# A change to a kernel

A Trainium2 kernel in Tile for eight cores. Each change is traced through the code before it is run; then its result is given, and at the end why.

## The inputs

From the reference program:

~~~python
kernel_name = 'mk_seq_postln_d1_jaxref_r8_f2b1ae'
~~~

The reference program's inputs, by name, type and shape, before any split over the cores:

~~~text
L0_attn_hidden_states: bfloat16 [2, 512, 512]
L0_attn_w_in: bfloat16 [1284, 512]
L0_attn_conv_w: bfloat16 [768, 4]
L0_attn_conv_b: bfloat16 [768]
L0_attn_A_log: bfloat16 [4]
L0_attn_D: bfloat16 [4]
L0_attn_dt_bias: bfloat16 [4]
L0_attn_w_out: bfloat16 [512, 512]
L0_attn_ln1_w: bfloat16 [512]
L0_attn_ln2_w: bfloat16 [512]
L0_attn_gate_w: bfloat16 [1792, 512]
L0_attn_up_w: bfloat16 [1792, 512]
L0_attn_down_w: bfloat16 [512, 1792]
L0_ffn_w_gate: bfloat16 [1376, 512]
L0_ffn_w_up: bfloat16 [1376, 512]
L0_ffn_w_down: bfloat16 [512, 1376]
~~~

## The kernel

This version passes the check below.

~~~python
import contextlib
import concourse.bass as bass
from concourse import mybir
ALL = ("core_a", "core_b", "hbm")
BF = mybir.dt.bfloat16
F32 = mybir.dt.float32
ACTF = mybir.ActivationFunctionType
OP = mybir.AluOpType
EPS = 1e-5
def input_shard_spec():
    return {
        "L0_attn_hidden_states": ("core_a", None, None),
        "L0_attn_A_log": (("core_b", "hbm"),),
        "L0_attn_D": (("core_b", "hbm"),),
        "L0_attn_dt_bias": (("core_b", "hbm"),),
        "L0_attn_w_out": (ALL, None),
        "L0_attn_gate_w": (ALL, None),
        "L0_attn_up_w": (ALL, None),
        "L0_attn_down_w": (ALL, None),
        "L0_ffn_w_gate": (ALL, None),
        "L0_ffn_w_up": (ALL, None),
        "L0_ffn_w_down": (ALL, None),
    }
def kernel(tc, ins, outs):
    with contextlib.ExitStack() as es:
        _body(es, tc, ins, outs)
def _body(es, tc, ins, outs):
    nc = tc.nc
    V, S, G, PE, SP = nc.vector, nc.scalar, nc.gpsimd, nc.tensor, nc.sync
    es.enter_context(nc.allow_non_contiguous_dma(reason="small parameter vectors"))
    pool = es.enter_context(tc.sbuf_pool(name="sb", bufs=1))
    ps = es.enter_context(tc.psum_pool(name="ps", bufs=8))
    es.enter_context(tc.manual_schedule())
    shared = dict(fdj="q", fq="q", inter="i", sil="s", gs="g", Am="a", fg="a", gu_nat="s", dg="f", finter="f", xh="v", v2="v")
    def sb(shape, dtype, name):
        return pool.tile(shape, dtype, name=name, tag=shared.get(name, name))
    def trp():
        return ps.tile([128, 1024], BF, name="T", tag="mm")
    def mmp():
        return ps.tile([128, 512], F32, name="mm", tag="mm")
    pid_t = PE.partition_id()
    b_t = pid_t // 4
    h_t = pid_t % 4
    hid = ins["L0_attn_hidden_states"]
    w_in = ins["L0_attn_w_in"]
    wo_d = sb([128, 8, 256], BF, "wo_d")
    bx_d = sb([128, 8, 256], BF, "bx_d")
    pieces = [(0, 4), (4, 8), (8, 14)]
    wp_d = [sb([128, 8, 128 * (hi - lo)], BF, f"wp{lo}_d") for lo, hi in pieces]
    wd2 = sb([128, 8, 14 * 64], BF, "wd2")
    fpieces = [(0, 6), (6, 11)]
    wd3 = [sb([128, 8, 128 * (hi - lo)], BF, f"wd3{lo}") for lo, hi in fpieces]
    wd4 = sb([128, 8, 11 * 64], BF, "wd4")
    yr = sb([128, 8, 128], BF, "yr")
    fsr = sb([128, 8, 4], F32, "fsr")
    fin = sb([128, 8, 256], BF, "fin")
    fin2 = sb([128, 8, 256], BF, "fin2")
    xT = sb([128, 4, 512], BF, "xT")
    wTx = sb([128, 4, 256], BF, "wTxb")
    wTc = sb([128, 4, 128], BF, "wTc")
    wTz = sb([128, 4, 128], BF, "wTz")
    SP.dma_start_transpose(out=xT[:, 0:2, :], in_=hid[0, :, 0:256])
    SP.dma_start_transpose(out=xT[:, 2:4, :], in_=hid[0, :, 256:512])
    SP.dma_start_transpose(out=wTx[:], in_=w_in[512:768, :])
    gun = sb([112, 4, 512], BF, "gu_nat")
    pid_s = SP.partition_id()
    h_s = pid_s % 4
    SP.dma_start_transpose(out=wTc[:], in_=w_in[bass.ds(h_s * 128 + 768, 128), :])
    SP.dma_start_transpose(out=wTz[:], in_=w_in[bass.ds(h_s * 128, 128), :])
    won = sb([64, 512], BF, "wo_nat")
    SP.dma_start(out=won[:], in_=ins["L0_attn_w_out"][:, :])
    fgn = sb([86, 4, 512], BF, "fg_nat")
    SP.dma_start(out=fgn[:, 0:2, :], in_=ins["L0_ffn_w_gate"].rearrange("(j p) d -> p j d", p=86))
    SP.dma_start(out=fgn[:, 2:4, :], in_=ins["L0_ffn_w_up"].rearrange("(j p) d -> p j d", p=86))
    fdn = sb([64, 1376], BF, "fd_nat")
    SP.dma_start(out=fdn[:], in_=ins["L0_ffn_w_down"][:, :])
    dn = sb([64, 1792], BF, "d_nat")
    SP.dma_start(out=dn[:], in_=ins["L0_attn_down_w"][:, :])
    x_own = sb([128, 512], BF, "x_own")
    SP.dma_start(out=x_own[:], in_=hid[0, bass.ds(h_s * 128, 128), :])
    ln1 = sb([128, 4], BF, "ln1")
    prm = sb([10, 128], BF, "prm")
    cwr = sb([6, 512], BF, "cwr")
    S.dma_start(out=ln1[:], in_=ins["L0_attn_ln1_w"].rearrange("(k p) -> p k", p=128))
    S.dma_start(out=cwr[:], in_=ins["L0_attn_conv_w"].rearrange("(j p) t -> j (p t)", p=128))
    S.preload_act_table_set("natural_log_exp_and_others")
    hpf = sb([128, 3], F32, "hpf")
    idt = sb([128, 128], BF, "idt")
    V.memset(idt[:], 0.0)
    G.affine_select(out=idt[:], in_=idt[:], compare_op=OP.not_equal, fill=1.0, base=0, pattern=[[-1, 128]], channel_multiplier=1)
    ones = sb([128, 512], BF, "ones")
    V.memset(ones[:], 1.0)
    G.dma_start(out=prm[0:4, :], in_=ins["L0_attn_ln2_w"].rearrange("(k p) -> k p", p=128))
    G.dma_start(out=prm[4:10, :], in_=ins["L0_attn_conv_b"].rearrange("(j p) -> j p", p=128))
    pid_g = G.partition_id()
    h_g = pid_g % 4
    wdt = sb([128, 4], BF, "wdt")
    G.dma_start(out=wdt[:], in_=w_in[bass.ds(h_g + 1280, 1), :].rearrange("o (k p) -> p (o k)", p=128))
    def scalar(i):
        n = ("L0_attn_A_log", "L0_attn_D", "L0_attn_dt_bias")[i]
        G.dma_start(out=hpf[:, i : i + 1], in_=ins[n][:].unsqueeze(0).to_broadcast([128, 1]))
    scalar(2)
    scalar(0)
    scalar(1)
    zero = sb([128, 128], BF, "zero")
    V.memset(zero[:], 0.0)
    neg = sb([128, 128], BF, "neg")
    V.memset(neg[:], 0.0)
    ln1f = sb([128, 4], F32, "ln1f")
    trim = sb([128, 512], BF, "trim")
    G.affine_select(out=trim[:], in_=ones[:], compare_op=OP.is_ge, fill=0.0, base=0, pattern=[[1, 512]], channel_multiplier=-1)
    strict = sb([128, 128], BF, "strict")
    G.affine_select(out=strict[:], in_=ones[:, 0:128], compare_op=OP.is_gt, fill=0.0, base=0, pattern=[[-1, 128]], channel_multiplier=1)
    G.affine_select(out=neg[:], in_=neg[:], compare_op=OP.is_ge, fill=-30000.0, base=0, pattern=[[1, 128]], channel_multiplier=-1)
    onef = sb([128, 128], F32, "onef")
    V.memset(onef[:], 1.0)
    ysrc = sb([128, 8, 128], BF, "ysrc")
    V.memset(ysrc[:], 0.0)
    fsum = sb([128, 4], F32, "fsum")
    V.memset(fsum[:], 0.0)
    epsc = sb([128, 1], F32, "epsc")
    V.memset(epsc[:], EPS)
    c40 = sb([128, 1], F32, "c40")
    V.memset(c40[:], 40.0)
    mhalf = sb([128, 1], F32, "mhalf")
    V.memset(mhalf[:], -0.5)
    pre = sb([128, 515], BF, "pre")
    V.memset(pre[:, 0:3], 0.0)
    xw = sb([128, 4, 515], BF, "xw")
    V.memset(xw[:, :, 0:3], 0.0)
    rsx = sb([128, 515], F32, "rsx")
    V.memset(rsx[:, 0:3], 0.0)
    src3 = [sb([128, 16, 8 * (hi - lo)], BF, f"src3{lo}") for lo, hi in fpieces]
    V.memset(src3[1][:, 12:16, :], 0.0)
    fdq = sb([64, 11, 8, 16], BF, "fdq")
    V.memset(fdq[:, 10, :, :], 192.0)
    pid_v = V.partition_id()
    b_v = pid_v // 4
    h_v = pid_v % 4
    def bcast(dst, src, slot, pat="R p f -> S p R f", **kw):
        mode = kw or dict(repeat=pat)
        inc = cc.remote_dma_broadcast_einops(dst, src, remote_sem=cc.sems[slot], **mode)
        cc.wait_inc(cc.sems[slot], inc, acquire=[dst])
    def flat(t):
        return t[:].rearrange("p m s -> p (m s)")
    def warm(n):
        p = mmp()
        for _ in range(n):
            PE.matmul(p[:], ones[:, 0:128], ones[:], start=True, stop=True)
    warm(8)
    pf = sb([128, 10], F32, "pf")
    ln2f, cbf = pf[:, 0:4], pf[:, 4:10]
    cwf = sb([128, 4, 6], F32, "cwf")
    cwc = sb([128, 4], F32, "cwc")
    cbc = sb([128, 1], F32, "cbc")
    xq = sb([128, 4, 512], BF, "xq")
    def xscale(k):
        V.tensor_scalar(xw[:, k, 3:515], xT[:, k, :], ln1f[:, k : k + 1], None, OP.mult)
    V.tensor_copy(ln1f[:], ln1[:])
    S.activation(xq[:, 0, :], xT[:, 0, :], ACTF.Square)
    V.tensor_tensor(xq[:, 1, :], xT[:, 1, :], xT[:, 1, :], OP.mult)
    xscale(0)
    xscale(1)
    S.activation(xq[:, 2, :], xT[:, 2, :], ACTF.Square)
    S.dma_start(out=gun[:, 0:2, :], in_=ins["L0_attn_gate_w"].rearrange("(j p) d -> p j d", p=112))
    S.dma_start(out=gun[:, 2:4, :], in_=ins["L0_attn_up_w"].rearrange("(j p) d -> p j d", p=112))
    V.tensor_tensor(xq[:, 3, :], xT[:, 3, :], xT[:, 3, :], OP.mult)
    xscale(2)
    xscale(3)
    dg = sb([128, 13, 128], BF, "dg")
    def diag(eng, b):
        for tp in range(4):
            eng.tensor_scalar(dg[:, b * 4 + tp, :], idt[:], cwf[:, tp, b : b + 1] if b < 2 else cwc[:, tp : tp + 1], None, OP.mult)
    cc = es.enter_context(
        tc.collective(
            replica_groups=[list(range(8))],
            shared_outs=[bx_d[:], wo_d[:]] + [w[:] for w in wp_d + wd3] + [wd2[:], wd4[:], yr[:], fsr[:], fin[:], fin2[:]],
            sems=15,
        )
    )
    act = sb([128, 512], BF, "act")
    zs = sb([128, 512], BF, "zs")
    srcP = [sb([128, 16, 8 * (hi - lo)], BF, f"srcP{lo}") for lo, hi in pieces]
    srcO = sb([128, 64, 4], BF, "srcO")
    au = sb([128, 4], F32, "au")
    dt = sb([128, 4], F32, "dt")
    ru = sb([128, 4], F32, "ru")
    aa = sb([128, 4], F32, "aa")
    Am = sb([128, 4, 512], BF, "Am")
    Lm = sb([128, 3, 512], BF, "Lm")
    def proj(w):
        p = mmp()
        for k in range(4):
            PE.matmul(p[:], w[:, k, :], xw[:, k, 3:515], start=k == 0, stop=k == 3)
        return p
    def gutrans(half):
        t = trp()
        for k in range(4):
            for g in range(2):
                o = (k * 2 + g) * 112
                PE.transpose(t[:, o : o + 112], gun[:, 2 * g + half, k * 128 : k * 128 + 128], idt[0:112, 0:112])
        return t
    l2kg = sb([128, 4, 2], F32, "l2kg")
    def guevac(pi, so, t, to, cnt):
        V.tensor_tensor(
            srcP[pi][:].rearrange("p m (s b) -> p s b m", s=8)[:, :, so : so + cnt, :],
            t[:, 0:896].rearrange("p (s b m) -> p s b m", s=8, m=16)[:, :, to : to + cnt, :],
            l2kg[:].rearrange("p k g -> p (k g)").unsqueeze(2).unsqueeze(3).to_broadcast([128, 8, cnt, 16]),
            OP.mult,
        )
    rp = mmp()
    for k in range(4):
        PE.matmul(rp[:], ones[:, 0:128], xq[:, k, :], start=k == 0, stop=k == 3)
    tP = trp()
    for tp in range(4):
        PE.transpose(tP[:, 16 + 6 * tp : 22 + 6 * tp], cwr[:, tp::4], idt[0:6, 0:6])
    PE.transpose(tP[:, 0:10], prm[:], idt[0:10, 0:10])
    V.tensor_copy(cwf[:], tP[:, 16:40].rearrange("p (t j) -> p t j", t=4))
    diag(V, 1)
    diag(V, 0)
    V.tensor_copy(pf[:], tP[:, 0:10])
    cb40 = sb([128, 2], F32, "cb40")
    bxp = mmp()
    for j, o in ((0, 128), (1, 0)):
        for k in range(4):
            PE.matmul(bxp[:, j * 256 : j * 256 + 131], wTx[:, k, o : o + 128], xw[:, k, bass.ds(h_t * 128, 131)], start=k == 0, stop=k == 3)
    dtp = mmp()
    for c in range(4):
        for k in range(4):
            PE.matmul(dtp[:, 4 + c : 5 + c], xq[:, k, c * 128 : c * 128 + 128], ones[:, 0:1], start=k == 0, stop=k == 3)
    for c in range(4):
        for k in range(4):
            PE.matmul(dtp[:, c : c + 1], xw[:, k, c * 128 + 3 : c * 128 + 131], wdt[:, k : k + 1], start=k == 0, stop=k == 3)
    rs4 = sb([128, 4], F32, "rs4")
    S.activation(rsx[:, 3:515], rp[:], ACTF.Ln, bias=epsc[:], scale=1.0 / 512)
    S.activation(rsx[:, 3:515], rsx[:, 3:515], ACTF.Exp, scale=-0.5)
    S.activation(rs4[:], dtp[:, 4:8], ACTF.Ln, bias=epsc[:], scale=1.0 / 512)
    S.activation(rs4[:], rs4[:], ACTF.Exp, scale=-0.5)
    eA = sb([128, 1], F32, "eA")
    S.activation(eA[:], hpf[:, 0:1], ACTF.Exp)
    preo = sb([128, 2, 131], BF, "preo")
    V.tensor_tensor(
        preo[:],
        bxp[:].rearrange("p (j c) -> p j c", j=2)[:, :, 0:131],
        rsx[:, bass.ds(h_v * 128, 131)].unsqueeze(1).to_broadcast([128, 2, 131]),
        OP.mult,
    )
    du = sb([128, 4], F32, "du")
    V.tensor_tensor(du[:], dtp[:, 0:4], rs4[:], OP.mult)
    V.tensor_scalar(ru[:], du[:], hpf[:, 2:3], 0.0, OP.add, OP.max)
    V.tensor_scalar(cb40[:], cbf[:, 0:2], 40.0, None, OP.add)
    V.tensor_copy(cwc[:], cwf[:, :, bass.ds(h_v + 2, 1)])
    S.activation(au[:], du[:], ACTF.Abs, bias=hpf[:, 2:3])
    S.activation(au[:], au[:], ACTF.Exp, scale=-1.0)
    S.activation(au[:], au[:], ACTF.Ln, bias=1.0)
    cvo = mmp()
    for j, b in ((0, 1), (1, 0)):
        for tp in range(4):
            PE.matmul(cvo[:, j * 128 : j * 128 + 128], dg[:, b * 4 + tp, :], preo[:, j, tp : tp + 128], start=tp == 0, stop=tp == 3)
    vb = sb([128, 256], F32, "vb")
    for j, b in ((0, 1), (1, 0)):
        S.activation(vb[:, j * 128 : j * 128 + 128], cvo[:, j * 128 : j * 128 + 128], ACTF.Relu, bias=cb40[:, b : b + 1])
    S.activation(vb[:], vb[:], ACTF.Exp, scale=-1.0, bias=c40[:])
    S.activation(vb[:], vb[:], ACTF.Ln, bias=1.0)
    S.activation(vb[:], vb[:], ACTF.Exp, scale=-1.0)
    V.tensor_tensor(dt[:], au[:], ru[:], OP.add)
    V.tensor_scalar(aa[:], dt[:], eA[:], -1.0, OP.mult, OP.mult)
    for c in range(4):
        V.tensor_scalar(Am[:, c, 0 : 512 - 128 * c], trim[:, 0 : 512 - 128 * c], aa[:, c : c + 1], None, OP.mult)
    V.tensor_copy(cbc[:], cbf[:, bass.ds(h_v + 2, 1)])
    bxo = sb([128, 256], BF, "bxo")
    xao = sb([128, 128], BF, "xao")
    V.scalar_tensor_tensor(xao[:], cvo[:, 128:256], cbf[:, 0:1], vb[:, 128:256], OP.add, OP.mult)
    V.scalar_tensor_tensor(bxo[:, 0:128], cvo[:, 0:128], cbf[:, 1:2], vb[:, 0:128], OP.add, OP.mult)
    tA = gutrans(0)
    pc = proj(wTc)
    tO = trp()
    for k in range(4):
        PE.transpose(tO[:, k * 64 : k * 64 + 64], won[:, k * 128 : k * 128 + 128], idt[0:64, 0:64])
    offs = [(0, 0), (1, 0), (2, 0), (1, 384)]
    segs = [mmp(), mmp(), mmp()]
    for i in range(4):
        n = 512 - 128 * i
        bank, o = offs[i]
        PE.matmul(segs[bank][:, o : o + n], strict[:], Am[:, i, 0:n], start=True, stop=False)
        for j in range(i + 1, 4):
            m = 512 - 128 * j
            PE.matmul(segs[bank][:, o + n - m : o + n], ones[:, 0:128], Am[:, j, 0:m], start=False, stop=False)
        PE.matmul(segs[bank][:, o : o + 128], idt[:], neg[:], start=False, stop=True)
        if i == 0:
            tX = trp()
            PE.transpose(tX[:, 0:128], xao[:], idt[:])
            V.tensor_copy(bxo[:, 128:256], tX[:, 0:128])
            bcast(bx_d[:], bxo[:], 0)
    for bank, n in ((0, 512), (1, 512), (2, 256)):
        S.activation(Lm[:, bank, 0:n], segs[bank][:, 0:n], ACTF.Exp)
    S.preload_act_table_set("silu_and_others")
    G.tensor_scalar(dg[:, 12, :], idt[:], hpf[:, 1:2], None, OP.mult)
    diag(V, 2)
    V.tensor_tensor(pre[:, 3:515], pc[:], rsx[:, 3:515], OP.mult)
    V.tensor_copy(srcO[:].rearrange("p c h -> p h c"), tO[:, 0:256].rearrange("p (h c) -> p h c", h=4))
    bcast(wo_d[:], flat(srcO), 1)
    V.tensor_copy(l2kg[:], ln2f[:].unsqueeze(2).to_broadcast([128, 4, 2]))
    guevac(0, 0, tA, 0, 4)
    bcast(wp_d[0][:], flat(srcP[0]), 2)
    dp = sb([64, 14, 8, 16], BF, "d_perm")
    for q in range(2):
        G.tensor_copy(
            dp[:, 7 * q : 7 * q + 7, :, :].rearrange("p b r m -> p r b m"),
            dn[:].rearrange("p (r b m) -> p r b m", r=8, m=16)[:, :, 7 * q : 7 * q + 7, :],
        )
    guevac(1, 0, tA, 4, 3)
    V.tensor_reduce(fsum[0:86, 0:1], fgn[:, 0:2, :], mybir.AxisListType.XY, OP.add, apply_absolute_value=True)
    cvc = mmp()
    for tp in range(4):
        PE.matmul(cvc[:], dg[:, 8 + tp, :], pre[:, tp : tp + 512], start=tp == 0, stop=tp == 3)
    S.activation(act[:], cvc[:], ACTF.Silu, bias=cbc[:])
    pz = proj(wTz)
    zr = sb([128, 512], F32, "zr")
    V.tensor_tensor(zr[:], pz[:], rsx[:, 3:515], OP.mult)
    S.activation(zs[:], zr[:], ACTF.Silu)
    bx = bx_d[:, bass.ds(b_t * 4, 4), :]
    xg = bx_d[:, bass.ds(pid_g // 4 * 4, 4), :]
    xdt = sb([128, 4, 128], BF, "xdt")
    for c in range(4):
        G.tensor_scalar(xdt[:, c, :], xg[:, c, 128:256], dt[:, c : c + 1], None, OP.mult)
    atts = [mmp(), mmp(), mmp()]
    am = sb([128, 3, 512], BF, "am")
    for i in range(4):
        n = 512 - 128 * i
        bank, o = offs[i]
        PE.matmul(atts[bank][:, o : o + n], bx[:, i, 0:128], act[:, i * 128 : 512], start=True, stop=True)
    for bank, n in ((0, 512), (1, 512), (2, 256)):
        V.tensor_tensor(am[:, bank, 0:n], atts[bank][:, 0:n], Lm[:, bank, 0:n], OP.mult)
    fdj = sb([64, 1376], BF, "fdj")
    S.activation(fdj[:], fdn[:], ACTF.Abs, accum_out=fsum[0:64, 2:3])
    fgj = sb([86, 1024], BF, "fgj")
    S.activation(fgj[:].rearrange("p (j d) -> p j d", j=2), fgn[:, 2:4, :], ACTF.Abs, accum_out=fsum[0:86, 1:2])
    S.preload_act_table_set("natural_log_exp_and_others")
    tB = gutrans(1)
    yp = mmp()
    for c in range(4):
        PE.matmul(yp[:, c * 128 : c * 128 + 128], bx[:, c, 128:256], dg[:, 12, :], start=c == 0, stop=False)
    for i in range(4):
        n = 512 - 128 * i
        bank, o = offs[i]
        PE.matmul(yp[:, 512 - n : 512], xdt[:, i, :], am[:, bank, o : o + n], start=False, stop=i == 3)
    V.tensor_tensor(ysrc[:, bass.ds(b_v * 4, 4), :], yp[:].rearrange("p (c r) -> p c r", c=4), zs[:].rearrange("p (c r) -> p c r", c=4), OP.mult)
    bcast(yr[:], ysrc[:], 3, rearrange="R p S f -> S p R f")
    guevac(1, 3, tB, 0, 1)
    bcast(fsr[:], fsum[:], 5)
    bcast(wp_d[1][:], flat(srcP[1]), 4)
    guevac(2, 0, tB, 1, 6)
    bcast(wp_d[2][:], flat(srcP[2]), 6)
    fst = sb([128, 4], F32, "fst")
    src2 = sb([128, 14 * 64], BF, "src2")
    t = trp()
    for bi in range(14):
        PE.transpose(t[:, bi * 64 : bi * 64 + 64], dp[:, bi, :, :].rearrange("p r m -> p (r m)"), idt[0:64, 0:64])
    S.copy(src2[:], t[:, 0:896])
    bcast(wd2[:, :, 0:448], src2[:, 0:448], 7)
    bcast(wd2[:, :, 448:896], src2[:, 448:896], 8)
    opT = [mmp(), mmp()]
    for p in opT:
        PE.matmul(p[:, 0:256], zero[:], ones[:, 0:256], start=True, stop=False)
    for k in range(4):
        PE.matmul(opT[k // 2][:, k % 2 * 128 : k % 2 * 128 + 128], x_own[:, k * 128 : k * 128 + 128], idt[:], start=False, stop=False)
    warm(3)
    fq = sb([86, 4, 512], BF, "fq")
    def quant(i):
        q = fq[:, 2 * i : 2 * i + 2, :]
        V.tensor_scalar(q, fgn[:, 2 * i : 2 * i + 2, :], finv[0:86, i : i + 1], 192.0, OP.mult, OP.add)
        V.tensor_scalar(q, q, 193.0, 191.0, OP.min, OP.max)
    def fqtrans(g):
        t = trp()
        for k in range(4):
            for m in range(2):
                o = k * 172 + m * 86
                PE.transpose(t[:, o : o + 86], fq[:, 2 * g + m, k * 128 : k * 128 + 128], idt[0:86, 0:86])
        tv = t[:, 0:688].rearrange("p (k c) -> p k c", k=4)
        da, db = (x[:].rearrange("p m (k g b) -> p g k b m", k=4, g=2)[:, g] for x in src3)
        S.activation(da, tv[:, :, 0:96].rearrange("p k (b m) -> p k b m", m=16), ACTF.Copy, bias=-192.0)
        S.activation(db[:, :, 0:4, :], tv[:, :, 96:160].rearrange("p k (b m) -> p k b m", m=16), ACTF.Copy, bias=-192.0)
        S.activation(db[:, :, 4, 0:12], tv[:, :, 160:172], ACTF.Copy, bias=-192.0)
    wov = wo_d[:].rearrange("p r (c h) -> p h (r c)", h=4)
    def ych(h):
        return yr[:, bass.ds(b_t * 4 + h, 1), :].rearrange("p o f -> p (o f)")
    for k in range(4):
        for h in range(4):
            PE.matmul(opT[k // 2][:, k % 2 * 128 : k % 2 * 128 + 128], wov[:, h, k * 128 : k * 128 + 128], ych(h), start=False, stop=h == 3 and k % 2 == 1)
    h1p = [sb([128, 2, 128], BF, "h1a"), sb([128, 2, 128], BF, "h1b")]
    h1k = [h1p[k // 2][:, k % 2, :] for k in range(4)]
    ov = [p[:, 0:256].rearrange("p (k r) -> p k r", k=2) for p in opT]
    sq = sb([128, 4, 128], BF, "sq")
    V.tensor_copy(h1p[0][:], ov[0])
    S.copy(h1p[1][:], ov[1])
    S.activation(sq[:, 0:2, :], ov[0], ACTF.Square)
    S.activation(sq[:, 2:4, :], ov[1], ACTF.Square)
    V.tensor_reduce(fst[:], fsr[:].rearrange("p r f -> p f r"), mybir.AxisListType.X, OP.add)
    ftot = sb([128, 1], F32, "ftot")
    ftt = sb([128, 1], F32, "ftt")
    inter = sb([128, 14, 128], BF, "inter")
    sil = sb([128, 14, 128], BF, "sil")
    gs = sb([128, 14, 128], BF, "gs")
    rsB = sb([128, 129], F32, "rsB")
    rs2 = rsB[:, 128:129]
    wpv = [w[:].rearrange("p r (m s) -> p s (r m)", m=16) for w in wp_d]
    def gu(p, g, lo, hi):
        for bi in range(lo, hi):
            pi = [i for i, (a, b) in enumerate(pieces) if a <= bi < b][0]
            a, b = pieces[pi]
            for k in range(4):
                PE.matmul(p[:, (bi - lo) * 128 : (bi - lo) * 128 + 128], wpv[pi][:, (k * 2 + g) * (b - a) + bi - a, :], h1k[k], start=k == 0, stop=k == 3)
    groups = [(0, 4), (4, 8), (8, 11), (11, 14)]
    xh = sb([128, 512], F32, "xh")
    src4 = sb([128, 11 * 64], BF, "src4")
    for gi, (lo, hi) in enumerate(groups):
        n = (hi - lo) * 128
        pg = mmp()
        gu(pg, 0, lo, hi)
        if gi == 0:
            fsp = mmp()
            PE.matmul(fsp[:, 0:4], onef[:], fst[:], start=True, stop=True)
            ssp = mmp()
            for k in range(4):
                PE.matmul(ssp[:, 0:128], ones[:, 0:128], sq[:, k, :], start=k == 0, stop=k == 3)
            for k in range(4):
                PE.matmul(ssp[:, 128:129], sq[:, k, :], ones[:, 0:1], start=k == 0, stop=k == 3)
            rst = sb([128, 129], F32, "rst")
            S.activation(rst[:], ssp[:, 0:129], ACTF.Ln, bias=epsc[:], scale=1.0 / 512)
            S.activation(rsB[:], rst[:], ACTF.Exp, scale=-0.5)
            S.preload_act_table_set("silu_and_others")
            fsc = sb([128, 4], F32, "fsc")
            V.tensor_scalar(fsc[:], fsp[:, 0:4], 1.0 / (1376 * 512), None, OP.mult)
            finv = sb([128, 4], F32, "finv")
            V.tensor_scalar(finv[:], fsc[:], EPS, None, OP.add)
            V.reciprocal(finv[:], finv[:])
            quant(0)
        pu = mmp()
        gu(pu, 1, lo, hi)
        if gi == 0:
            tH = trp()
            for k in range(4):
                PE.transpose(tH[:, k * 128 : k * 128 + 128], h1k[k], idt[:])
        V.tensor_tensor(gs[:, lo:hi, :], pg[:, 0:n].rearrange("p (b r) -> p b r", r=128), rsB[:, 0:128].unsqueeze(1).to_broadcast([128, hi - lo, 128]), OP.mult)
        S.activation(sil[:, lo:hi, :], gs[:, lo:hi, :], ACTF.Silu)
        if gi == 0:
            V.tensor_tensor(xh[:], tH[:, 0:512], x_own[:], OP.add)
        V.tensor_tensor(inter[:, lo:hi, :], pu[:, 0:n].rearrange("p (b r) -> p b r", r=128), sil[:, lo:hi, :], OP.mult)
        if gi == 0:
            quant(1)
        if gi == 0:
            fqtrans(0)
        if gi == 1:
            fqtrans(1)
            bcast(wd3[0][:], flat(src3[0]), 9)
            bcast(wd3[1][:], flat(src3[1]), 10)
        if gi == 1:
            V.tensor_scalar(ftot[:], fsc[:, 0:1], fsc[:, 1:2], fsc[:, 2:3], OP.mult, OP.mult)
            V.tensor_scalar(ftot[:], ftot[:], 2.0**-18, None, OP.mult)
    fdv = fdn[:].rearrange("p (r c) -> p r c", r=8)
    fd_o = fdq[:, 0:10, :, :].rearrange("p b r m -> p r b m")
    V.tensor_scalar(fd_o, fdv[:, :, 0:160].rearrange("p r (b m) -> p r b m", m=16), finv[0:64, 2:3], 192.0, OP.mult, OP.add)
    V.tensor_scalar(fdq[:, 10, :, 0:12], fdv[:, :, 160:172], finv[0:64, 2:3], 192.0, OP.mult, OP.add)
    V.tensor_scalar(fdq[:], fdq[:], 193.0, 191.0, OP.min, OP.max)
    mp = mmp()
    for bi in range(14):
        PE.matmul(mp[:], inter[:, bi, :], wd2[:, :, bi * 64 : bi * 64 + 64], start=bi == 0, stop=bi == 13)
    t = trp()
    for bi in range(11):
        PE.transpose(t[:, bi * 64 : bi * 64 + 64], fdq[:, bi, :, :].rearrange("p r m -> p (r m)"), idt[0:64, 0:64])
    S.activation(src4[:], t[:, 0:704], ACTF.Copy, bias=-192.0)
    bcast(wd4[:, :, 0:384], src4[:, 0:384], 11)
    bcast(wd4[:, :, 384:704], src4[:, 384:704], 12)
    warm(2)
    v1 = sb([128, 512], F32, "v1")
    vs1 = sb([128, 1], F32, "vs1")
    V.scalar_tensor_tensor(v1[:], mp[:], rs2, xh[:], OP.mult, OP.add, accum_out=vs1[:])
    xc = [sb([128, 256], BF, f"xc{i}") for i in range(2)]
    xcp = [sb([128, 2, 128], BF, f"xcT{i}") for i in range(2)]
    for i in range(2):
        V.tensor_scalar(xc[i][:], v1[:, 256 * i : 256 * i + 256], 512.0, vs1[:], OP.mult, OP.subtract)
    for i in range(2):
        t = trp()
        for k in range(2):
            PE.transpose(t[:, k * 128 : k * 128 + 128], xc[i][:, k * 128 : k * 128 + 128], idt[:])
        (S.copy if i == 0 else V.tensor_copy)(xcp[i][:], t[:, 0:256].rearrange("p (k r) -> p k r", k=2))
    st = sb([128, 6], F32, "st")
    mv = sb([128, 2], F32, "mv")
    ve = sb([128, 1], F32, "ve")
    rsa = sb([128, 1], F32, "rsa")
    V.bn_stats(st[:], v1[:])
    V.bn_aggr(mv[:], st[:])
    V.tensor_scalar(ve[:], mv[:, 1:2], EPS, None, OP.add)
    G.tensor_tensor(rsa[:], ve[:], mhalf[:], OP.pow)
    x2 = sb([128, 512], F32, "x2")
    fgv = [w[:].rearrange("p r (m s) -> p s (r m)", m=16) for w in wd3]
    finter = sb([128, 11, 128], BF, "finter")
    fg = sb([128, 11, 128], BF, "fg")
    for fi, (lo, hi) in enumerate(((0, 3), (3, 6), (6, 9), (9, 11))):
        pg, pu = mmp(), mmp()
        for g, p in ((0, pg), (1, pu)):
            for bi in range(lo, hi):
                for k in range(4):
                    PE.matmul(p[:, (bi - lo) * 128 : (bi - lo) * 128 + 128], fgv[bi // 6][:, (k * 2 + g) * (6 - bi // 6) + bi % 6, :], xcp[k // 2][:, k % 2, :], start=k == 0, stop=k == 3)
        n = (hi - lo) * 128
        S.copy(fg[:, lo:hi, :], pg[:, 0:n])
        V.tensor_tensor(finter[:, lo:hi, :], pu[:, 0:n].rearrange("p (b r) -> p b r", r=128), fg[:, lo:hi, :], OP.mult)
        if fi == 0:
            V.tensor_scalar(x2[:], v1[:], mv[:, 0:1], rsa[:], OP.subtract, OP.mult)
            V.tensor_scalar(ftt[:], ftot[:], rsa[:], rsa[:], OP.mult, OP.mult)
    S.preload_act_table_set("natural_log_exp_and_others")
    fp = mmp()
    for bi in range(11):
        PE.matmul(fp[:], finter[:, bi, :], wd4[:, :, bi * 64 : bi * 64 + 64], start=bi == 0, stop=bi == 10)
    v2 = sb([128, 512], F32, "v2")
    V.scalar_tensor_tensor(v2[:], fp[:], ftt[:], x2[:], OP.mult, OP.add)
    st2 = sb([128, 6], F32, "st2")
    mv2 = sb([128, 2], F32, "mv2")
    rsb = sb([128, 1], F32, "rsb")
    V.bn_stats(st2[:], v2[:])
    V.bn_aggr(mv2[:], st2[:])
    S.activation(rsb[:], mv2[:, 1:2], ACTF.Ln, bias=epsc[:])
    S.activation(rsb[:], rsb[:], ACTF.Exp, scale=-0.5)
    o2 = [sb([128, 256], BF, "o2a"), sb([128, 256], BF, "o2b")]
    for i in range(2):
        V.tensor_scalar(o2[i][:], v2[:, 256 * i : 256 * i + 256], mv2[:, 0:1], rsb[:], OP.subtract, OP.mult)
    bcast(fin[:], o2[0][:], 13)
    bcast(fin2[:], o2[1][:], 14)
    with tc.If(pid_s == 0):
        ov = outs[0][:].flatten_outer_dims().rearrange("(r p) f -> p r f", p=128)
        SP.dma_start(out=ov[:, :, 0:256], in_=fin[:])
        SP.dma_start(out=ov[:, :, 256:512], in_=fin2[:])
~~~

## The check

Each version is built for the chip and then run in the instruction-level simulator with its race detector on. The run must end, and the outputs must be finite and agree with the reference within bounds. A version can fail by a data race, a semaphore race, a deadlock, NaN or inf, wrong values, a read of memory that it has not written, or a refusal by the build. The simulator fills memory that was never written with NaN and refuses most reads of bytes that still belong to an earlier tile. Tile gives a tile its slot at its first write; tiles of one tag take their slots in the order in which the code first writes them, while other ready work may be reordered; a deadlock over slots is found when the kernel is built.

## Change 1, to the kernel above

~~~diff
--- before.py
+++ after.py
@@ -102,6 +102,7 @@
     scalar(2)
     scalar(0)
     scalar(1)
+    G.dma_start(out=gun[:, 2:4, :], in_=ins["L0_attn_up_w"].rearrange("(j p) d -> p j d", p=112))
     zero = sb([128, 128], BF, "zero")
     V.memset(zero[:], 0.0)
     neg = sb([128, 128], BF, "neg")
@@ -120,16 +121,14 @@
     V.memset(fsum[:], 0.0)
     epsc = sb([128, 1], F32, "epsc")
     V.memset(epsc[:], EPS)
-    c40 = sb([128, 1], F32, "c40")
-    V.memset(c40[:], 40.0)
     mhalf = sb([128, 1], F32, "mhalf")
     V.memset(mhalf[:], -0.5)
     pre = sb([128, 515], BF, "pre")
     V.memset(pre[:, 0:3], 0.0)
     xw = sb([128, 4, 515], BF, "xw")
     V.memset(xw[:, :, 0:3], 0.0)
-    rsx = sb([128, 515], F32, "rsx")
-    V.memset(rsx[:, 0:3], 0.0)
+    rsx = sb([128, 512], F32, "rsx")
+    rso = sb([128, 131], F32, "rso")
     src3 = [sb([128, 16, 8 * (hi - lo)], BF, f"src3{lo}") for lo, hi in fpieces]
     V.memset(src3[1][:, 12:16, :], 0.0)
     fdq = sb([64, 11, 8, 16], BF, "fdq")
@@ -147,24 +146,24 @@
         p = mmp()
         for _ in range(n):
             PE.matmul(p[:], ones[:, 0:128], ones[:], start=True, stop=True)
-    warm(8)
+    warm(7)
     pf = sb([128, 10], F32, "pf")
     ln2f, cbf = pf[:, 0:4], pf[:, 4:10]
     cwf = sb([128, 4, 6], F32, "cwf")
     cwc = sb([128, 4], F32, "cwc")
     cbc = sb([128, 1], F32, "cbc")
-    xq = sb([128, 4, 512], BF, "xq")
+    xq = sb([128, 4, 515], BF, "xq")
+    V.memset(xq[:, :, 0:3], 0.0)
     def xscale(k):
         V.tensor_scalar(xw[:, k, 3:515], xT[:, k, :], ln1f[:, k : k + 1], None, OP.mult)
     V.tensor_copy(ln1f[:], ln1[:])
-    S.activation(xq[:, 0, :], xT[:, 0, :], ACTF.Square)
-    V.tensor_tensor(xq[:, 1, :], xT[:, 1, :], xT[:, 1, :], OP.mult)
+    S.activation(xq[:, 0, 3:515], xT[:, 0, :], ACTF.Square)
+    S.dma_start(out=gun[:, 0:2, :], in_=ins["L0_attn_gate_w"].rearrange("(j p) d -> p j d", p=112))
+    V.tensor_tensor(xq[:, 1, 3:515], xT[:, 1, :], xT[:, 1, :], OP.mult)
     xscale(0)
     xscale(1)
-    S.activation(xq[:, 2, :], xT[:, 2, :], ACTF.Square)
-    S.dma_start(out=gun[:, 0:2, :], in_=ins["L0_attn_gate_w"].rearrange("(j p) d -> p j d", p=112))
-    S.dma_start(out=gun[:, 2:4, :], in_=ins["L0_attn_up_w"].rearrange("(j p) d -> p j d", p=112))
-    V.tensor_tensor(xq[:, 3, :], xT[:, 3, :], xT[:, 3, :], OP.mult)
+    S.activation(xq[:, 2, 3:515], xT[:, 2, :], ACTF.Square)
+    V.tensor_tensor(xq[:, 3, 3:515], xT[:, 3, :], xT[:, 3, :], OP.mult)
     xscale(2)
     xscale(3)
     dg = sb([128, 13, 128], BF, "dg")
@@ -208,18 +207,18 @@
             l2kg[:].rearrange("p k g -> p (k g)").unsqueeze(2).unsqueeze(3).to_broadcast([128, 8, cnt, 16]),
             OP.mult,
         )
-    rp = mmp()
+    rpo = mmp()
     for k in range(4):
-        PE.matmul(rp[:], ones[:, 0:128], xq[:, k, :], start=k == 0, stop=k == 3)
+        PE.matmul(rpo[:, 0:131], ones[:, 0:128], xq[:, k, bass.ds(h_t * 128, 131)], start=k == 0, stop=k == 3)
     tP = trp()
     for tp in range(4):
         PE.transpose(tP[:, 16 + 6 * tp : 22 + 6 * tp], cwr[:, tp::4], idt[0:6, 0:6])
     PE.transpose(tP[:, 0:10], prm[:], idt[0:10, 0:10])
+    S.activation(rso[:], rpo[:, 0:131], ACTF.Ln, bias=epsc[:], scale=1.0 / 512)
+    S.activation(rso[:], rso[:], ACTF.Exp, scale=-0.5)
     V.tensor_copy(cwf[:], tP[:, 16:40].rearrange("p (t j) -> p t j", t=4))
     diag(V, 1)
-    diag(V, 0)
     V.tensor_copy(pf[:], tP[:, 0:10])
-    cb40 = sb([128, 2], F32, "cb40")
     bxp = mmp()
     for j, o in ((0, 128), (1, 0)):
         for k in range(4):
@@ -227,13 +226,16 @@
     dtp = mmp()
     for c in range(4):
         for k in range(4):
-            PE.matmul(dtp[:, 4 + c : 5 + c], xq[:, k, c * 128 : c * 128 + 128], ones[:, 0:1], start=k == 0, stop=k == 3)
+            PE.matmul(dtp[:, 4 + c : 5 + c], xq[:, k, c * 128 + 3 : c * 128 + 131], ones[:, 0:1], start=k == 0, stop=k == 3)
     for c in range(4):
         for k in range(4):
             PE.matmul(dtp[:, c : c + 1], xw[:, k, c * 128 + 3 : c * 128 + 131], wdt[:, k : k + 1], start=k == 0, stop=k == 3)
+    rp = mmp()
+    for k in range(4):
+        PE.matmul(rp[:], ones[:, 0:128], xq[:, k, 3:515], start=k == 0, stop=k == 3)
+    for tp in range(4):
+        S.activation(dg[:, tp, :], idt[:], ACTF.Copy, scale=cwf[:, tp, 0:1])
     rs4 = sb([128, 4], F32, "rs4")
-    S.activation(rsx[:, 3:515], rp[:], ACTF.Ln, bias=epsc[:], scale=1.0 / 512)
-    S.activation(rsx[:, 3:515], rsx[:, 3:515], ACTF.Exp, scale=-0.5)
     S.activation(rs4[:], dtp[:, 4:8], ACTF.Ln, bias=epsc[:], scale=1.0 / 512)
     S.activation(rs4[:], rs4[:], ACTF.Exp, scale=-0.5)
     eA = sb([128, 1], F32, "eA")
@@ -242,13 +244,14 @@
     V.tensor_tensor(
         preo[:],
         bxp[:].rearrange("p (j c) -> p j c", j=2)[:, :, 0:131],
-        rsx[:, bass.ds(h_v * 128, 131)].unsqueeze(1).to_broadcast([128, 2, 131]),
+        rso[:].unsqueeze(1).to_broadcast([128, 2, 131]),
         OP.mult,
     )
+    ncb = sb([128, 2], F32, "ncb")
+    V.tensor_scalar(ncb[:], cbf[:, 0:2], -1.0, None, OP.mult)
     du = sb([128, 4], F32, "du")
     V.tensor_tensor(du[:], dtp[:, 0:4], rs4[:], OP.mult)
     V.tensor_scalar(ru[:], du[:], hpf[:, 2:3], 0.0, OP.add, OP.max)
-    V.tensor_scalar(cb40[:], cbf[:, 0:2], 40.0, None, OP.add)
     V.tensor_copy(cwc[:], cwf[:, :, bass.ds(h_v + 2, 1)])
     S.activation(au[:], du[:], ACTF.Abs, bias=hpf[:, 2:3])
     S.activation(au[:], au[:], ACTF.Exp, scale=-1.0)
@@ -259,21 +262,27 @@
             PE.matmul(cvo[:, j * 128 : j * 128 + 128], dg[:, b * 4 + tp, :], preo[:, j, tp : tp + 128], start=tp == 0, stop=tp == 3)
     vb = sb([128, 256], F32, "vb")
     for j, b in ((0, 1), (1, 0)):
-        S.activation(vb[:, j * 128 : j * 128 + 128], cvo[:, j * 128 : j * 128 + 128], ACTF.Relu, bias=cb40[:, b : b + 1])
-    S.activation(vb[:], vb[:], ACTF.Exp, scale=-1.0, bias=c40[:])
-    S.activation(vb[:], vb[:], ACTF.Ln, bias=1.0)
-    S.activation(vb[:], vb[:], ACTF.Exp, scale=-1.0)
+        S.activation(vb[:, j * 128 : j * 128 + 128], cvo[:, j * 128 : j * 128 + 128], ACTF.Exp, bias=ncb[:, b : b + 1], scale=-1.0)
+    S.activation(rsx[:], rp[:], ACTF.Ln, bias=epsc[:], scale=1.0 / 512)
+    S.activation(rsx[:], rsx[:], ACTF.Exp, scale=-0.5)
     V.tensor_tensor(dt[:], au[:], ru[:], OP.add)
     V.tensor_scalar(aa[:], dt[:], eA[:], -1.0, OP.mult, OP.mult)
+    bxo = sb([128, 256], BF, "bxo")
+    xao = sb([128, 128], BF, "xao")
+    V.tensor_scalar(vb[:], vb[:], 1.0, 1e38, OP.add, OP.min)
+    V.scalar_tensor_tensor(xao[:], cvo[:, 128:256], cbf[:, 0:1], vb[:, 128:256], OP.add, OP.divide)
+    V.scalar_tensor_tensor(bxo[:, 0:128], cvo[:, 0:128], cbf[:, 1:2], vb[:, 0:128], OP.add, OP.divide)
     for c in range(4):
         V.tensor_scalar(Am[:, c, 0 : 512 - 128 * c], trim[:, 0 : 512 - 128 * c], aa[:, c : c + 1], None, OP.mult)
     V.tensor_copy(cbc[:], cbf[:, bass.ds(h_v + 2, 1)])
-    bxo = sb([128, 256], BF, "bxo")
-    xao = sb([128, 128], BF, "xao")
-    V.scalar_tensor_tensor(xao[:], cvo[:, 128:256], cbf[:, 0:1], vb[:, 128:256], OP.add, OP.mult)
-    V.scalar_tensor_tensor(bxo[:, 0:128], cvo[:, 0:128], cbf[:, 1:2], vb[:, 0:128], OP.add, OP.mult)
+    diag(V, 2)
+    pc = proj(wTc)
+    tX = trp()
+    PE.transpose(tX[:, 0:128], xao[:], idt[:])
+    V.tensor_copy(bxo[:, 128:256], tX[:, 0:128])
+    bcast(bx_d[:], bxo[:], 0)
+    V.tensor_tensor(pre[:, 3:515], pc[:], rsx[:], OP.mult)
     tA = gutrans(0)
-    pc = proj(wTc)
     tO = trp()
     for k in range(4):
         PE.transpose(tO[:, k * 64 : k * 64 + 64], won[:, k * 128 : k * 128 + 128], idt[0:64, 0:64])
@@ -287,37 +296,24 @@
             m = 512 - 128 * j
             PE.matmul(segs[bank][:, o + n - m : o + n], ones[:, 0:128], Am[:, j, 0:m], start=False, stop=False)
         PE.matmul(segs[bank][:, o : o + 128], idt[:], neg[:], start=False, stop=True)
-        if i == 0:
-            tX = trp()
-            PE.transpose(tX[:, 0:128], xao[:], idt[:])
-            V.tensor_copy(bxo[:, 128:256], tX[:, 0:128])
-            bcast(bx_d[:], bxo[:], 0)
     for bank, n in ((0, 512), (1, 512), (2, 256)):
         S.activation(Lm[:, bank, 0:n], segs[bank][:, 0:n], ACTF.Exp)
     S.preload_act_table_set("silu_and_others")
     G.tensor_scalar(dg[:, 12, :], idt[:], hpf[:, 1:2], None, OP.mult)
-    diag(V, 2)
-    V.tensor_tensor(pre[:, 3:515], pc[:], rsx[:, 3:515], OP.mult)
     V.tensor_copy(srcO[:].rearrange("p c h -> p h c"), tO[:, 0:256].rearrange("p (h c) -> p h c", h=4))
     bcast(wo_d[:], flat(srcO), 1)
     V.tensor_copy(l2kg[:], ln2f[:].unsqueeze(2).to_broadcast([128, 4, 2]))
     guevac(0, 0, tA, 0, 4)
     bcast(wp_d[0][:], flat(srcP[0]), 2)
-    dp = sb([64, 14, 8, 16], BF, "d_perm")
-    for q in range(2):
-        G.tensor_copy(
-            dp[:, 7 * q : 7 * q + 7, :, :].rearrange("p b r m -> p r b m"),
-            dn[:].rearrange("p (r b m) -> p r b m", r=8, m=16)[:, :, 7 * q : 7 * q + 7, :],
-        )
     guevac(1, 0, tA, 4, 3)
+    pz = proj(wTz)
+    zr = sb([128, 512], F32, "zr")
+    V.tensor_tensor(zr[:], pz[:], rsx[:], OP.mult)
     V.tensor_reduce(fsum[0:86, 0:1], fgn[:, 0:2, :], mybir.AxisListType.XY, OP.add, apply_absolute_value=True)
     cvc = mmp()
     for tp in range(4):
         PE.matmul(cvc[:], dg[:, 8 + tp, :], pre[:, tp : tp + 512], start=tp == 0, stop=tp == 3)
     S.activation(act[:], cvc[:], ACTF.Silu, bias=cbc[:])
-    pz = proj(wTz)
-    zr = sb([128, 512], F32, "zr")
-    V.tensor_tensor(zr[:], pz[:], rsx[:, 3:515], OP.mult)
     S.activation(zs[:], zr[:], ACTF.Silu)
     bx = bx_d[:, bass.ds(b_t * 4, 4), :]
     xg = bx_d[:, bass.ds(pid_g // 4 * 4, 4), :]
@@ -352,6 +348,12 @@
     bcast(wp_d[1][:], flat(srcP[1]), 4)
     guevac(2, 0, tB, 1, 6)
     bcast(wp_d[2][:], flat(srcP[2]), 6)
+    dp = sb([64, 14, 8, 16], BF, "d_perm")
+    for q in range(2):
+        G.tensor_copy(
+            dp[:, 7 * q : 7 * q + 7, :, :].rearrange("p b r m -> p r b m"),
+            dn[:].rearrange("p (r b m) -> p r b m", r=8, m=16)[:, :, 7 * q : 7 * q + 7, :],
+        )
     fst = sb([128, 4], F32, "fst")
     src2 = sb([128, 14 * 64], BF, "src2")
     t = trp()
~~~

### Trace

1. Hunks in order.
- `gun[:, 2:4, :]` is loaded from G's queue instead of S's; tag `s`.
- `c40` goes; `rsx` shrinks to [128, 512]; `rso` [128, 131] F32 is new.
- `warm(7)`; `xq` becomes [128, 4, 515] with columns 0:3 zeroed; squares go to 3:515; the gate load moves up S's queue.
- `rpo` (131 columns) is a new PSUM tile before `tP`; `rp` is computed after `dtp`. `rso` gets Ln and Exp. `diag(V, 0)` becomes four S copies.
- `preo` uses `rso`; `ncb` replaces `cb40`; `vb` becomes exp, add, min, then a divide.
- `diag(V, 2)`, `pc`, `tX`, broadcast 0 and `pre` move up; `pz` and `zr` precede `cvc`; `dp` moves down G's queue.

2. Every renamed or reshaped buffer needs all its readers matched. `rsx` is read by `pre` and `zr`, both now `rsx[:]` with 512 columns; `preo` reads `rso[:]`. `xq` is read by `rpo`, `dtp` at `c * 128 + 3 : c * 128 + 131` (c=3 gives 387:515) and `rp` at `3:515`. `c40` and `cb40` were read only by the removed activations. No stale reader remains.

3. The window `bass.ds(h_t * 128, 131)` of `xq`: h=0 reads 0..130, h=1 reads 128..258, h=3 reads 384..514, the last column of 515. Window column j corresponds to `xw` column h*128+j, the same window that `bxp` uses, so scale and data align. For h=0 columns 0..2 are written by `V.memset(xq[:, :, 0:3], 0.0)`, before any reader.

4. Do those three columns break the conv padding? The sum is 0, so rso = exp(-0.5 ln 1e-5), about 316, where `rsx` used to hold 0. The partner is `bxp` from `xw[:, :, 0:3]`, memset to 0, and 0 times 316 is 0. The padding survives.

5. Sigmoid algebra. Old: clamp, exp, ln, exp(-), giving 1/(1+e^-x). New: `ACTF.Exp, bias=ncb, scale=-1.0` gives exp(-x-b), since ACTIVATE computes func(scale*in + bias). Then `V.tensor_scalar(vb[:], vb[:], 1.0, 1e38, OP.add, OP.min)`, then (cvo + cbf) / vb. For j=0, b=1: `ncb[:, 1]` pairs with `cbf[:, 1:2]`; for j=1, b=0: `ncb[:, 0]` with `cbf[:, 0:1]`. Operand order is (in0 + scalar) / in1, as SiLU needs. If x fell below about -88, Exp would give inf inside `vb` until the min; a LayerNorm-scale conv output is not near that, and the min bounds the quotient. `ncb` is written on V after `V.tensor_copy(pf[:], ...)`.

6. Legality. The divide has one PSUM tensor (`cvo`) and one SBUF tensor (`vb`), within the Trainium skill's VectorE limit of one PSUM tensor input. A hardware divide exists in the Vector ALU (the skill names it for Reciprocal); it does not list every op accepted as op1, so a small doubt remains. `S.activation(dg[:, tp, :], idt[:], ACTF.Copy, scale=cwf[:, tp, 0:1])` uses a per-partition F32 SBUF scale, which the ScalarE page allows; Copy is filler in every table set. The result is idt times cwf at block 0, exactly `diag(V, 0)`, in `dg` 0..3.

7. PSUM slots, 8 of tag `mm`. First writes: warm 0, rpo 1, tP 2, bxp 3, dtp 4, rp 5, cvo 6, pc 7, then tX on 0, tA on 1, tO on 2, segs on 3, 4, 5, pz on 6, then cvc, atts, tB and yp. Releases:
- tX waits for warm, long finished on PE.
- tA waits for rpo, read by S's `rso` Ln.
- tO waits for tP, read by two V copies.
- segs wait for bxp (`preo`), dtp (`du`, `rs4`) and rp (`rsx` Ln).
- pz waits for cvo, read last by the two V divides.
- pc is released by `pre`, which cvc needs.
- tX is released by its V copy, tA by `guevac(1, 0, tA, 4, 3)` and tO by the `srcO` copy.

8. Can a fixed order on each engine close a cycle over these? S: `rso`, four copies (need V's `cwf`), rs4, eA, au, vb Exp, `rsx`, Lm. V: `cwf`, diag 1, pf, preo (needs rso, bxp), ..., vb min (needs S), divides, Am, diag 2, `bxo` copy (needs tX), `pre` (needs pc and rsx), srcO, guevacs, `zr`. PE: rpo, tP, bxp, dtp, rp, cvo, pc, tX, tA, tO, segs, pz, cvc. V's `pre` waits on pc, which precedes tX on PE, and on rsx, which precedes Lm on S. PE's segs need Am, which V issues before the `bxo` copy. PE's cvc needs `pre`, which V issues before `zr`; `zr` needs pz, issued before cvc. Every edge goes forward in the listing.

9. G's queue: `dp` now follows `xdt`, which waits for all cores' broadcast 0. Broadcast 0's source needs xao and bxo only, neither of which depends on `dp`. The first reader of `dp` is the 14 transposes after `bcast(wp_d[2][:], ...)`, later than its writes. The intervening `guevac` calls read `l2kg` and `tB`. No loop appears. The broadcast's issuing engine is not printed, but its listed order against `dp` is consistent either way.

10. `gun`: G writes halves 2:4 and S writes 0:2, disjoint. `gutrans` reads both after Tile's dependencies on both transfers; no raw semaphore covers it. `sil`, on the same tag, is written after tB. The broadcast slots keep numbers 0..14 against `sems=15`, one use each.

11. `dg` is written by V, S and G in separate blocks (4..7, 0..3, 8..11, 12), each before its matmuls. `diag(V, 2)` reads `cwc`, copied on V earlier. `rsx` is wholly written by the Ln before Exp, so the dropped memset leaves nothing unwritten; `rso` likewise covers 131 of 131.

12. Space: growth is about 524 + 24 bytes, less the removed small tiles. A rough sum of the pool is near 203,000 of about 212,800 bytes, about 10 KiB below the limit.

13. Nothing found leads to a failure. The riskiest new access is the `xq` window for h=0 and h=3, closed by `V.memset(xq[:, :, 0:3], 0.0)` and the width 515. The remaining doubt is `OP.divide` as a second op on V with a PSUM input, and an inf in Exp for extreme inputs. The forecast is a pass.

Verdict before the run: it passes the check (chance of passing: 81 in 100).

### Result

The version produced NaN or inf.

~~~text
concourse.bass_interp.WorkerFailure: Worker process crashed during simulation: 1 (exit code 1), 2 (exit code 1), 3 (exit code 1), 4 (exit code 1), 5 (exit code 1), 6 (exit code 1), 7 (exit code 1), 8 (exit code 1)
Worker 1 raised NotImplementedError: DVE TensorScalarPtr wait:S[DVE_88]>=35 out=[dt.bfloat16@xao_343_set:[[128, 128], [1, 128]]] in=[dt.float32@mm_326_set+128:[[512, 128], [1, 128]], dt.float32@pf_207_set+4:[[10, 128], [1, 1]], dt.float32@vb_335_set+128:[[256, 128], [1, 128]]] op0=AluOpType.add reverse0=False op1=AluOpType.divide reverse1=False apply_transpose=False is_tensor_scalar_addr=False is_scalar_tensor_tensor=True is_tensor_tensor_scan=False negate_second_output=False  update:S[DVE_88]++1 layer=timed_kernel: divide has no VectorE implementation on trn2 (neuron-cc rejects it); use GpSim [cut]
(The other workers' errors are in this exception's `raised`, and on stderr.)
~~~

## Trying a fix

Step 6 left the divide as a small doubt; the run settles it. The message has every worker crash, and worker 1's error is NotImplementedError, not a NaN: a VectorE `TensorScalarPtr` with op0 add and op1 divide, output `xao`, inputs `cvo` from column 128, `pf` from column 4 (`cbf[:, 0:1]`) and `vb` from column 128. VectorE has no divide on trn2. The message is cut after "use GpSim", likely naming GpSimd, which cannot read `cvo` in PSUM. The change swapped `OP.mult` for `OP.divide` in the line that writes `xao`; the line for `bxo[:, 0:128]` has the same slip. The repair must supply 1/(1 + exp(-x)) in `vb` before both lines and multiply by it. `V.reciprocal` in place serves both and keeps the shortened sigmoid, without the old clamp and extra ScalarE passes.

~~~diff
--- before.py
+++ after.py
@@ -271,6 +271,7 @@
     xao = sb([128, 128], BF, "xao")
     V.tensor_scalar(vb[:], vb[:], 1.0, 1e38, OP.add, OP.min)
-    V.scalar_tensor_tensor(xao[:], cvo[:, 128:256], cbf[:, 0:1], vb[:, 128:256], OP.add, OP.divide)
-    V.scalar_tensor_tensor(bxo[:, 0:128], cvo[:, 0:128], cbf[:, 1:2], vb[:, 0:128], OP.add, OP.divide)
+    V.reciprocal(vb[:], vb[:])
+    V.scalar_tensor_tensor(xao[:], cvo[:, 128:256], cbf[:, 0:1], vb[:, 128:256], OP.add, OP.mult)
+    V.scalar_tensor_tensor(bxo[:, 0:128], cvo[:, 0:128], cbf[:, 1:2], vb[:, 0:128], OP.add, OP.mult)
     for c in range(4):
         V.tensor_scalar(Am[:, c, 0 : 512 - 128 * c], trim[:, 0 : 512 - 128 * c], aa[:, c : c + 1], None, OP.mult)
~~~

The reciprocal already runs on V for `finv`, and add with mult is the pair the passing kernel used, so both refused instructions are gone. It works in place on `vb`: no space, slot or broadcast count changes. At the 1e38 bound it gives 1e-38, finite even if flushed to zero. The failed instruction already lay behind `rso`, the ScalarE copies into `dg` and `preo`. The later part, with moved broadcasts and `dp`, has not been shown to run, and a hidden race there is the main risk. Chance of passing: 87 in 100.

The patched version produced NaN or inf.

~~~text
concourse.bass_interp.WorkerFailure: Worker process crashed during simulation: 5 (exit code 1), 6 (exit code 1), 7 (exit code 1)
Worker 5 raised bass_rust.NonfiniteError: dt.float32@mm_326_set+128:[[512, 128], [1, 128]]_acted has 65 nonfinite elements, 0.396728515625%
(The other workers' errors are in this exception's `raised`, and on stderr.)
~~~

### A second try, on top of the first

The first fault is gone: the divide is no longer refused, and an overflow step 5 dismissed now shows. Worker 5 reports an `_acted` tensor on `mm_326` from column 128: 65 nonfinite of 128 × 128 = 16384 elements, 0.3967%. In the first message `mm_326` was `cvo`, so this is likely the `ACTF.Exp` of the j=1 half, block 0. It computes exp(-(cvo + cbf)), which exceeds fp32 once the sum falls below about -88. The old Relu with `cb40` and `c40` bounded the sum at -40; the change dropped both. The added `OP.min` at 1e38 runs after the Exp, too late. The repair must bound the sum first, for both halves. V can add `cbf` and take the maximum with -40 into `vb`; one Exp over `vb` follows and `ncb` goes.

~~~diff
--- before.py
+++ after.py
@@ -248,6 +248,4 @@
         OP.mult,
     )
-    ncb = sb([128, 2], F32, "ncb")
-    V.tensor_scalar(ncb[:], cbf[:, 0:2], -1.0, None, OP.mult)
     du = sb([128, 4], F32, "du")
     V.tensor_tensor(du[:], dtp[:, 0:4], rs4[:], OP.mult)
@@ -263,5 +261,6 @@
     vb = sb([128, 256], F32, "vb")
     for j, b in ((0, 1), (1, 0)):
-        S.activation(vb[:, j * 128 : j * 128 + 128], cvo[:, j * 128 : j * 128 + 128], ACTF.Exp, bias=ncb[:, b : b + 1], scale=-1.0)
+        V.tensor_scalar(vb[:, j * 128 : j * 128 + 128], cvo[:, j * 128 : j * 128 + 128], cbf[:, b : b + 1], -40.0, OP.add, OP.max)
+    S.activation(vb[:], vb[:], ACTF.Exp, scale=-1.0)
     S.activation(rsx[:], rp[:], ACTF.Ln, bias=epsc[:], scale=1.0 / 512)
     S.activation(rsx[:], rsx[:], ACTF.Exp, scale=-0.5)
~~~

The Exp argument is now at most 40, so `vb` is at most about 2.4e17 and its reciprocal about 4e-18: finite, and the bound the passing kernel had. The new V lines need `cvo`, whose inputs `preo` and `dg` come earlier, and the Exp comes before V's later use, so no cycle arises. Space shrinks by `ncb`. The remaining risk is a second cause of the 65 elements, or a hidden race in the moved broadcasts or `dp`. Chance of passing: 88 in 100.

The patched version passed the check.

The run confirms that both faults are gone in the simulator; the patched version was not run on a chip. The patch cures them. The reciprocal is the part that a chip build needs. The bound takes away an inf that the min would have caught, so by the arithmetic only the check needed it. The patch gives up the Exp straight from `cvo`: V now bounds both halves before one ScalarE pass. `OP.min` at 1e38 is left idle and could go. The first try rightly described its code as "without the old clamp", but a sigmoid without a bound did not pass the second run.

## Why change 1 failed

Two rules decide the case. VectorE has no divide on trn2; this comes from the first message, while the Trainium skill's VectorE page describes the divide ALU operations as stages of the `Reciprocal` program. And the simulator stops at an activation whose result is nonfinite, even where a later line would bound it; this comes from the second message. That the overflow came from a sum below about -88 is borne out by the last run: the bound at -40 was the only new guard, and the check then passed.

Before the change, a multiply by a sigmoid built on ScalarE avoided the first fault, and the Relu at +40 held the exponent at 40 or less, which avoided the second.

By the message the compiler rejects the divide, so this version would not reach a chip. An inf alone would become 1e38 at the min and be harmless in arithmetic (not run).

The trace in hindsight. Step 6 went wrong. It passed `OP.divide` because "a hardware divide exists in the Vector ALU (the skill names it for Reciprocal)". A stage inside the `Reciprocal` program is not a second op that `scalar_tensor_tensor` accepts. The step noted the doubt and still closed. In the printed code `V.reciprocal(finv[:], finv[:])` showed how the passing kernel inverts on V, and no V line there used `divide`; its one `OP.pow` is on G. That was a cue, not proof.

Step 5 was wrong too, in its range for the conv output and not in its algebra. It named the threshold of about -88, then relied on a LayerNorm-scale output and on the min. The second run stopped with 65 nonfinite elements, and the patched version, which bounds the sum first, passed. The removed Relu with `cb40` was the cue: it had bounded this exponent.

The order of first writes in step 7 recounts correctly.

To carry over. When a rewrite puts a new ALU op on VectorE, require evidence for that op in that instruction form; an internal divide stage of `Reciprocal` is not such evidence. When it also drops a clamp ahead of `Exp`, bound the exponent before the activation unless its range is shown to be safe, since a min afterwards leaves the inf on the way.
